# A change to a kernel

A Trainium2 kernel in raw Bass. Each change is traced through the code before it is run; then its result is given, and at the end why.

## The inputs

The reference program's inputs, by name, type and shape:

~~~text
x: float32 [8, 256, 512]
ctx_2048: float32 [8, 256, 512]
L0_xattn_Wh: float32 [4, 128, 128]
L0_xattn_wg_w: float32 [512, 512]
L0_xattn_wo_w: float32 [512, 512]
L0_xattn_gn_gamma: float32 [512]
L0_xattn_gn_beta: float32 [512]
L0_ffn_w1: float32 [1408, 512]
L0_ffn_w2: float32 [512, 1408]
L0_ffn_w3: float32 [1408, 512]
L1_xattn_Wi: float32 [1536, 16]
L1_xattn_bi: float32 [16]
L1_xattn_Wf: float32 [1536, 16]
L1_xattn_bf: float32 [16]
L1_xattn_ln_scale: float32 [512]
L1_ffn_norm_w: float32 [512]
L1_ffn_gate_w: float32 [32, 512]
L1_ffn_w13: float32 [32, 512, 512]
L1_ffn_w2: float32 [32, 256, 512]
L1_ffn_shared_gate_w: float32 [512, 256]
L1_ffn_shared_up_w: float32 [512, 256]
L1_ffn_shared_down_w: float32 [256, 512]
~~~

## The kernel

This version passes the check below. Parts that the changes do not touch are left out, as marked.

~~~python
from contextlib import ExitStack, contextmanager
import numpy as np
import concourse.bass as bass
from concourse import mybir
ALU = mybir.AluOpType
ACT = mybir.ActivationFunctionType
AX = mybir.AxisListType
F32 = mybir.dt.float32
F32R = mybir.dt.float32r
BF16 = mybir.dt.bfloat16
I32 = mybir.dt.int32
U32 = mybir.dt.uint32
ds = bass.ds
P = 128
B, S, D = 8, 256, 512
KD = D // P
CB = S // P
T = B * S
NT = T // P
LN_EPS = 1e-5
# ... lines 21 to 27 left out
NH = 16
DH = D // NH
HG = P // DH
NG = NH // HG
M_EPS = 1e-6
MASKED = -1e30
NE, TOPK, FI = 32, 4, 256
# ... lines 35 to 39 left out
class Steps:
    def __init__(self, eng, sem):
        self.eng, self.sem, self.n, self.base = eng, sem, 0, 0
    def did(self, ins):
        ins.then_inc(self.sem, 1)
        self.n += 1
    def settle(self):
        self.eng.wait_ge(self.sem, self.base + self.n)
    def then(self, ins):
        self.did(ins)
        self.settle()
    @contextmanager
    def loop(self, lo, hi, per):
        before = self.n
# ... lines 54 to 71 left out
    before = (r[:, None] < r[None, :]).astype(np.float32)
# ... lines 73 to 78 left out
def program(nc, a, out, upto=99):
    with ExitStack() as top:
        held = [ExitStack(), []]
        def sem(name):
            held[1].append(held[0].enter_context(nc.semaphore(name)))
            return held[1][-1]
# ... lines 85 to 97 left out
        def psum(st, name, shape, dt=F32):
            return st.enter_context(nc.psum_tensor(name, shape, dt))
        def sbuf(st, name, shape, dt=F32):
            return st.enter_context(nc.sbuf_tensor(name, shape, dt))
        x = sbuf(top, "x_res", [P, NT, D])
        ident = sbuf(top, "ident", [P, P])
        powers = sbuf(top, "powers", [P, 2])
# ... lines 105 to 112 left out
        with ExitStack() as st:
# ... lines 114 to 116 left out
            with ExitStack() as sr:
                retention(nc, sr, sem, sbuf, psum, a, x, x_rows, ctx_rows, ident, powers, tern, w_mean, raw, kt_d, vc_d, upto)
            if upto >= 2:
                bit_ffn(nc, st, sem, sbuf, psum, a, x, ident, powers, tern, w_mean, early)
        clear_semaphores()
        if upto >= 3:
            tail = Tail(front, sbuf)
            rows = Rows(nc, front, sem, sbuf)
            with ExitStack() as st:
                mlstm(nc, st, sem, sbuf, psum, scratch_dram, a, x, ident, powers, early, tail, rows, kt_d, vc_d, upto)
        if upto >= 4:
            with ExitStack() as st:
                experts(nc, st, sem, sbuf, psum, scratch_dram, y_d, a, x, ident, powers, early[2], early[3], tail, rows, out)
# ... lines 130 to 137 left out
class Norm:
    def __init__(self, nc, st, sem, sbuf, name, lanes):
        self.nc = nc
        self.st6 = sbuf(st, f"{name}_st6", [P, lanes, 6])
        self.mv = sbuf(st, f"{name}_mv", [P, lanes, 2])
        self.ve = sbuf(st, f"{name}_ve", [P, lanes])
        self.rstd = sbuf(st, f"{name}_rstd", [P, lanes])
        self.var_ready = sem(f"{name}_var_ready")
        self.rstd_ready = sem(f"{name}_rstd_ready")
    def stats(self, steps, sources, eps):
        for c, src in enumerate(sources):
            steps.did(self.nc.vector.bn_stats(self.st6[:, c, :], src))
        steps.settle()
        self.nc.vector.tensor_copy(self.ve[:, 0:1], self.st6[:, 0, 0:1])
        for c in range(len(sources)):
            steps.did(self.nc.vector.bn_aggr(self.mv[:, c, :], self.st6[:, c, :]))
        steps.settle()
        self.nc.vector.tensor_scalar(self.ve[:, 0:len(sources)], self.mv[:, 0:len(sources), 1], eps, None,
                                     ALU.add).then_inc(self.var_ready, 1)
    def power(self, pool, powers, n, lanes):
        pool.wait_ge(self.var_ready, n)
        self.nc.gpsimd.tensor_tensor(self.rstd[:, 0:lanes], self.ve[:, 0:lanes],
                                     powers[:, 0:1].to_broadcast([P, lanes]), ALU.pow).then_inc(self.rstd_ready, 1)
def retention(nc, st, sem, sbuf, psum, a, x, x_rows, ctx_rows, ident, powers, tern, w_mean, raw, kt_d, vc_d, upto):
# ... lines 162 to 175 left out
    def abs_sum(act, j, src):
        act.wait_ge(raw_in[j], 16)
        nc.scalar.activation(tern[names[j]][:], src[:], ACT.Abs, accum_out=rsum[:, j:j + 1]).then_inc(abs_done, 1)
    def mean(pool, steps, j):
# ... lines 180 to 183 left out
        nc.gpsimd.tensor_tensor(wrec[:, j:j + 1], m, powers[:, 1:2], ALU.pow).then_inc(mean_ready, 1)
# ... lines 185 to 202 left out
    with ExitStack() as sa:
# ... lines 204 to 211 left out
        xn = sbuf(sa, "xn", [P, CB, D])
# ... lines 213 to 217 left out
        norm = Norm(nc, sa, sem, sbuf, "ln0", CB)
# ... lines 219 to 263 left out
        def _(pool):
            steps = Steps(pool, pool_step)
            nc.gpsimd.memset(zeros[:], 0.0).then_inc(fill_done, 1)
            nc.gpsimd.memset(powers[:, 0:1], -0.5).then_inc(fill_done, 1)
            nc.gpsimd.memset(powers[:, 1:2], -1.0).then_inc(fill_done, 1)
# ... lines 269 to 277 left out
        def _(dve):
            steps = Steps(dve, dve_step)
            def normalise(b, i, u):
# ... lines 281 to 283 left out
                dve.wait_ge(norm.rstd_ready, b + 1)
                for c in range(CB):
                    nc.vector.tensor_scalar(xn[:, c, :], x[:, ds(CB * b + c, 1), :], norm.mv[:, c, 0:1],
                                            norm.rstd[:, c:c + 1], ALU.subtract, ALU.mult).then_inc(xn_ready, 1)
# ... lines 288 to 413 left out
    with ExitStack() as sb_:
# ... lines 415 to 424 left out
        norm = Norm(nc, sb_, sem, sbuf, "gn", CB)
# ... lines 426 to 441 left out
        def _(pool):
# ... lines 443 to 445 left out
            nc.gpsimd.tensor_tensor(wrec[:, 1:3], w_mean[:, 1:3], powers[:, 1:2].to_broadcast([P, 2]),
                                    ALU.pow).then_inc(mean_ready, 1)
# ... lines 448 to 511 left out
        def _(dve):
            steps = Steps(dve, dve_step)
            def normalise(b, between=None):
# ... lines 515 to 518 left out
                dve.wait_ge(norm.rstd_ready, b + 1)
                for c in range(CB):
                    nc.vector.tensor_scalar(y[:, c, :], o_bank[c][:], norm.mv[:, c, 0:1], norm.rstd[:, c:c + 1],
# ... lines 522 to 563 left out
def bit_ffn(nc, st, sem, sbuf, psum, a, x, ident, powers, tern, w_mean, early):
# ... lines 565 to 568 left out
    xn = sbuf(st, "f_xn", [P, D])
# ... lines 570 to 595 left out
    norm = Norm(nc, st, sem, sbuf, "ln1", 1)
# ... lines 597 to 630 left out
    def _(sp):
        wraw, bias, lns, future = early
        for k, n in enumerate(("Wi", "Wf")):
            sp.dma_start(wraw[:, :, k * NH:(k + 1) * NH],
                         a["L1_xattn_" + n].rearrange("(k p) n -> p k n", p=P)).then_inc(early_in, 16)
        for k, n in enumerate(("bi", "bf")):
            sp.dma_start(bias[k * NH:(k + 1) * NH, :],
# ... lines 638 to 643 left out
    def _(pool):
# ... lines 645 to 647 left out
        def scales(t, par):
            pool.wait_ge(xs_ready, t + 1)
            after(pool, u_used, t - 1)
            nc.gpsimd.tensor_tensor(d13[:, par], deq[:, par:par + 1].to_broadcast([P, 2]), w_mean[:, 0:2],
                                    ALU.mult).then_inc(d_ready, 1)
        def moments(t):
            norm.power(pool, powers, t + 1, 1)
            after(pool, xn_ready, t)
            nc.gpsimd.tensor_tensor(nmean[:], norm.mv[:, 0, 0:1], minus[:], ALU.mult).then_inc(nmean_ready, 1)
            pool.wait_ge(norm.rstd_ready, t + 1)
            pool.wait_ge(nmean_ready, t + 1)
            nc.gpsimd.tensor_tensor(nmr[:], nmean[:], norm.rstd[:, 0:1], ALU.mult).then_inc(nmr_ready, 1)
# ... lines 660 to 729 left out
    def _(act):
        def normal(t):
            act.wait_ge(nmr_ready, t + 1)
            after(act, xq_ready, t)
            nc.scalar.activation(xn[:], x[:, ds(t, 1), :].rearrange("p o d -> p (o d)"), ACT.Identity,
                                 bias=nmr[:], scale=norm.rstd[:, 0:1]).then_inc(xn_ready, 1)
        def grid_x(t):
            act.wait_ge(xs_ready, t + 1)
            act.wait_ge(xn_ready, t + 1)
            nc.scalar.activation(xn[:], xn[:], ACT.Identity, bias=round_up[:], scale=scl[:]).then_inc(xa_ready, 1)
# ... lines 740 to 789 left out
    def _(dve):
        steps = Steps(dve, dve_step)
        nc.vector.tensor_copy(identb[:], ident[:]).then_inc(idb_ready, 1)
        def spread(src, bigs, step, scale, ready):
            steps.then(nc.vector.tensor_reduce(bigs[:], src[:], AX.X, ALU.max, apply_absolute_value=True))
            steps.then(nc.vector.tensor_scalar(step, bigs[:], Q_EPS, 1.0 / 127.0, ALU.max, ALU.mult))
            nc.vector.reciprocal(scale[:], step).then_inc(ready, 1)
        def integers(dst, src, done):
            nc.vector.tensor_scalar(dst[:], src[:], ROUND, 127.0, ALU.subtract, ALU.min).then_inc(done, 1)
        def moments(t):
            after(dve, xn_ready, t)
            norm.stats(steps, [x[:, ds(t, 1), :]], LN_EPS)
        def spread_x(t, par):
# ... lines 803 to 805 left out
            spread(xn, big, deq[:, par:par + 1], scl, xs_ready)
        def integers_x(t):
            dve.wait_ge(xa_ready, t + 1)
            after(dve, xqt_ps, t)
            integers(xq, xn, xq_ready)
# ... lines 811 to 827 left out
        def tile(t, par):
            inner = not isinstance(t, int)
            if inner or t >= 2:
                steps.settle()
# ... lines 832 to 858 left out
        steps.settle()
# ... lines 860 to 862 left out
class Tail:
    W = DH + 1
    def __init__(self, st, sbuf):
        n = CB * NH
        self.all = sbuf(st, "tail", [P, 4096])
# ... lines 868 to 871 left out
        heads = lambda v: v.rearrange("p (c h e) -> p c h e", c=CB, h=NH)
        columns = lambda v: v.rearrange("p (c h) -> p c h", c=CB)
        self.raw, self.h, self.sq = heads(take(n * self.W)), heads(take(n * DH)), heads(take(n * DH))
        self.nrm, self.nrm2, self.var, self.rs, self.floor = (columns(take(n)) for _ in range(5))
        self.last_h = self.sq
        self.last_nrm, self.last_nrm2, self.last_var, self.last_rs = (columns(take(n)) for _ in range(4))
        self.gw = take(D)[0:NE]
class Rows:
    def __init__(self, nc, st, sem, sbuf):
        self.both = sbuf(st, "e_rows", [P, 4 * CB * D])
# ... lines 882 to 891 stand in the diff
    W = DH + 1
    WIDE = 3
    negm_d = scratch_dram("negm_d", [BH, S])
# ... lines 895 to 897 left out
    xn = sbuf(st, "m_xn", [P, CB, D])
    aq = rows.both[:, 0:2 * KD * S].rearrange("p (u k n) -> p u k n", u=2, k=KD)
    ak = rows.both[:, 2 * KD * S:].rearrange("p (u k n) -> p u k n", u=2, k=KD)
    gts = sbuf(st, "m_gts", [2 * NH, B, S])
# ... lines 902 to 907 left out
    nm = sbuf(st, "h_negm", [P, 2, NH, 3, P])
    gst = sbuf(st, "h_g", [P, 2, CB, NH])
    va = sbuf(st, "h_v", [P, 2, CB, NH + WIDE - 1, W])
    dm = sbuf(st, "h_d", [P, 2, HG, 3, P])
    cm = sbuf(st, "h_c", [P, 2, HG, 3 * P])
    hr = [sbuf(st, "h_raw", [P, CB, NH, W])[:], tail.raw]
    hb = tail.h
    sq, nrm, nrm2, var, rs = tail.sq, tail.nrm, tail.nrm2, tail.var, tail.rs
# ... lines 916 to 918 left out
    gbank = [t[:].rearrange("p c h w -> p (c h w)")[0:2 * NH, 0:S] for t in pvb]
# ... lines 920 to 925 left out
    q_stored = [sem(f"m_q_stored{u}") for u in range(2)]
# ... lines 927 to 934 left out
    (fills, dve_step, g_staged, v_staged, masked, d_ready, qk_ps, c_ready, pv_ps, h_sb, h_read, scaled,
     sq_ready, var_ready, rs_ready, factor_ready, pool_step) = (
        sem("h_" + n) for n in ("fills", "dve_step", "g_staged", "v_staged", "masked", "d_ready", "qk_ps",
                                "c_ready", "pv_ps", "h_sb", "h_read", "scaled", "sq_ready",
                                "var_ready", "rs_ready", "factor_ready", "pool_step"))
    block = st.enter_context(nc.Block())
    OPEN = 2
    HF = NH // 2
# ... lines 943 to 952 left out
    def part(n):
        return slice(BB * NH * n, BB * NH * (n + 1))
    @block.sync
    def _(sp):
# ... lines 957 to 959 left out
        def store_q(b):
            sp.wait_ge(xt_sb, 2 * b + 2)
            sp.dma_start(qt_d[b:b + 1].rearrange("b p n -> p (b n)"),
                         aq[:, b % 2].rearrange("p k n -> p (k n)")).then_inc(q_stored[b % 2], 16)
        def gate_rows(b):
            sp.wait_ge(g_sb, b + 1)
            for k, dst in enumerate((ig, fg)):
                sp.dma_start(dst[NH * b:NH * (b + 1), :], gts[NH * k:NH * (k + 1), b, :]).then_inc(rows_in[b // BB], 16)
# ... lines 968 to 973 left out
        def decay_rows(b, u, lo, hi):
            sp.dma_start(nm[:, u, lo:hi, 0:2, :].rearrange("p h c s -> p h (c s)"),
                         negm_d[ds(b * NH + lo, hi - lo), :].rearrange("(o h) s -> o h s", o=1)
# ... lines 977 to 987 left out
        for b in range(B - 1):
# ... lines 989 to 993 left out
            if b == 5:
                store_negm(0)
                sp.wait_ge(q_stored[0], 16)
# ... lines 997 to 1001 left out
        decay_rows(0, 0, HF, NH)
# ... lines 1003 to 1006 left out
        for u in range(2):
            sp.wait_ge(q_stored[u], 16 * (B // 2))
# ... lines 1009 to 1019 left out
        sp.dma_start(rows.nw[:], a["L1_ffn_norm_w"].rearrange("(o d) -> o d", o=1).partition_broadcast(P)
                     .rearrange("p o d -> p (o d)")).then_inc(rows.e_in, 16)
        sp.dma_start(tail.gw, a["L1_ffn_gate_w"]).then_inc(rows.e_in, 16)
    @block.gpsimd
    def _(pool):
        for b in range(B):
            norms[b % 2].power(pool, powers, b // 2 + 1, CB)
        steps = Steps(pool, pool_step)
        nc.gpsimd.memset(va[:], 1.0).then_inc(fills, 1)
        def weigh(b, u):
            pool.wait_ge(h_sb, NG * b + NG)
            nc.gpsimd.tensor_tensor(hb, hr[u][:, :, :, 0:DH],
                                    lns[:].rearrange("p (h e) -> p h e", e=DH).unsqueeze(1).to_broadcast([P, CB, NH, DH]),
                                    ALU.mult).then_inc(scaled, 1)
        def finish(b, u):
            weigh(b, u)
            pool.wait_ge(var_ready, OPEN + b + 1)
            nc.gpsimd.tensor_tensor(rs.rearrange("p c h -> p (c h)"), var.rearrange("p c h -> p (c h)"),
                                    powers[:, 0:1].to_broadcast([P, CB * NH]), ALU.pow).then_inc(rs_ready, 1)
            pool.wait_ge(rs_ready, OPEN + b + 1)
            nc.gpsimd.tensor_tensor(rs, rs, nrm, ALU.mult).then_inc(factor_ready, 1)
            pool.wait_ge(factor_ready, OPEN + b + 1)
            pool.wait_ge(scaled, OPEN + b + 1)
            steps.then(nc.gpsimd.tensor_tensor(hb, hb, rs.unsqueeze(3).to_broadcast([P, CB, NH, DH]), ALU.mult))
            mine = x[:, ds(CB * b, CB), :]
            steps.then(nc.gpsimd.tensor_tensor(mine, mine, hb.rearrange("p c h e -> p c (h e)"), ALU.add))
        for opened in (rs_ready, factor_ready, scaled):
            pool.sem_inc(opened, OPEN)
# ... lines 1048 to 1058 stand in the diff
        def queries(b):
            u = b % 2
            if b >= 2:
                act.wait_ge(q_stored[u], 16 * (b // 2))
# ... lines 1063 to 1078 left out
        def stage_g(b, m, u):
            after(act, c_ready, 2 * NG * (b - 1))
            nc.scalar.copy(gst[:, u], g_t[:, :, ds(b * NH, NH)]).then_inc(g_staged, 1)
        def stage_v(b, m, u):
            act.wait_ge(v_ld[u], 16 * m + 16)
            nc.scalar.copy(va[:, u, :, 0:NH, 0:DH], cx[:, u].rearrange("p c (h e) -> p c h e", e=DH)).then_inc(v_staged, 1)
# ... lines 1085 to 1095 left out
        def take(b, k, u):
            if k == 0:
                act.wait_ge(h_read, OPEN + b - 1)
                act.wait_ge(scaled, OPEN + b - 1)
            act.wait_ge(pv_ps, NG * b + k + 1)
            nc.scalar.copy(hr[u][:, :, HG * k:HG * (k + 1), :], pvb[k % 2][:, :, 0:HG, :]).then_inc(h_sb, 1)
        def square(b, u):
            act.wait_ge(h_sb, NG * b + NG)
            act.wait_ge(var_ready, OPEN + b)
            act.wait_ge(factor_ready, OPEN + b)
            nc.scalar.activation(nrm, hr[u][:, :, :, DH], ACT.Abs).then_inc(h_read, 1)
            nc.scalar.activation(sq, hr[u][:, :, :, 0:DH], ACT.Square).then_inc(sq_ready, 1)
        def batch(b, m, u, first=False, final=False):
            for k in range(NG):
                if k < NG - 1:
                    decays(b, k + 1, u)
                elif not final:
# ... lines 1113 to 1124 left out
            if not final:
# ... lines 1126 to 1135 left out
        stage_g(0, 0, 0)
        decays(0, 0, 0)
        gates(B - 1)
# ... lines 1139 to 1148 stand in the diff
        def turn(b):
            u = b % 2
            for c in range(CB):
# ... lines 1152 to 1154 left out
                for k in range(KD):
                    last = nc.tensor.transpose(qk[:, 2 * u + c, k * P:(k + 1) * P], xn[:, c, k * P:(k + 1) * P], ident[:])
# ... lines 1157 to 1179 left out
        def spread_rows():
# ... lines 1181 to 1183 left out
            for j in range(HG):
                last = nc.tensor.matmul(opening[:, j], ident[r, j:j + 1].to_broadcast([BH // 2, P]), negm[r, :], start=True, stop=True)
            last.then_inc(spread, 1)
        def scores(b, k, u):
            n = NG * b + k
            for j in range(HG):
                if j % HH == 0:
                    after(pe, c_ready, 2 * n - 1 + j // HH)
                r = slice(DH * j, DH * (j + 1))
# ... lines 1193 to 1235 left out
    def _(dve):
        gate_steps = Steps(dve, g_step)
        def moments(b):
            norms[b % 2].stats(a_steps, [x[:, CB * b + c, :] for c in range(CB)], LN_EPS)
        def normalise(b):
            norm = norms[b % 2]
            dve.wait_ge(norm.rstd_ready, b // 2 + 1)
            for c in range(CB):
                if b:
                    dve.wait_ge(xt_ps, 2 * (b - 1) + c + 1)
                nc.vector.tensor_scalar(xn[:, c, :], x[:, CB * b + c, :], norm.mv[:, c, 0:1],
                                        norm.rstd[:, c:c + 1], ALU.subtract, ALU.mult).then_inc(xn_ready, 1)
# ... lines 1248 to 1260 left out
        def floor_columns():
            nc.vector.tensor_scalar(floor_t, tg[:, 1], M_EPS, None, ALU.add).then_inc(t_sb, 1)
        steps = Steps(dve, dve_step)
        def mask(m, k, u):
            heads = slice(HG * k, HG * (k + 1))
            dve.wait_ge(rows_ld[u][k // 2], 16 * m + 16)
            nc.vector.tensor_tensor(nm[:, u, heads, 0::2, :], nm[:, u, heads, 0:2, :],
                                    later.unsqueeze(1).unsqueeze(1).to_broadcast([P, HG, 2, P]),
                                    ALU.add).then_inc(masked, 1)
        def first_mask():
            dve.wait_ge(spread, 1)
            nc.vector.tensor_copy(nm[:, 0, 0:HG, 1, :], opening[:, :, P:S])
            nc.vector.tensor_tensor(nm[:, 0, 0:HG, 0::2, :], opening.rearrange("p h (c s) -> p h c s", s=P),
                                    future[:].unsqueeze(1).unsqueeze(1).to_broadcast([P, HG, 2, P]),
                                    ALU.add).then_inc(masked, 1)
        def weigh(b, k):
# ... lines 1277 to 1279 left out
            for f in range(2):
                heads = slice(HH * f, HH * (f + 1))
                dve.wait_ge(qk_ps, 2 * n + f + 1)
                nc.vector.scalar_tensor_tensor(cm[:, k % 2, heads], qk[:, heads, 0:3 * P], float(DH) ** -0.5,
                                               dm[:, k % 2, heads].rearrange("p j c n -> p j (c n)"),
                                               ALU.mult, ALU.mult).then_inc(c_ready, 1)
        def norms_of(b):
            dve.wait_ge(h_read, OPEN + b + 1)
            steps.then(nc.vector.scalar_tensor_tensor(nrm, nrm, M_EPS, floor_t[:, :, ds(b * NH, NH)], ALU.add, ALU.max))
            steps.then(nc.vector.reciprocal(nrm, nrm))
        def variance(b):
            dve.wait_ge(sq_ready, b + 1)
            dve.wait_ge(rs_ready, OPEN + b)
            steps.did(nc.vector.tensor_reduce(var, sq, AX.X, ALU.add))
        def scale(b):
            steps.then(nc.vector.tensor_tensor(nrm2, nrm, nrm, ALU.mult))
            steps.then(nc.vector.scalar_tensor_tensor(var, var, 1.0 / DH, nrm2, ALU.mult, ALU.mult))
            nc.vector.tensor_scalar(var, var, M_EPS, None, ALU.add).then_inc(var_ready, 1)
        def first_rows():
            dve.wait_ge(g_ps, B)
            dve.wait_ge(q_stored[0], 16 * (B // 2))
            dve.wait_ge(rows.norm.rstd_ready, 1)
            for c in range(CB):
# ... lines 1303 to 1308 stand in the diff
                if k < NG - 2:
                    mask(m, k + 2, u)
                elif not final:
                    mask(m + u, k + 2 - NG, 1 - u)
                if k == 1 and not first:
                    norms_of(b - 1)
                if k == 2 and not first:
# ... lines 1316 to 1324 stand in the diff
                    gate_scan(1)
            if first:
                gate_columns(1)
# ... lines 1328 to 1343 left out
        dve.sem_inc(h_read, OPEN)
        dve.sem_inc(var_ready, OPEN)
        first_mask()
        mask(0, 1, 0)
# ... lines 1348 to 1364 stand in the diff
    route = lists[:, 0:2 * ROUTES].rearrange("p (n m) -> p n m", n=2)
    unit_tile, unit_col = (lists[:, j * ROUTES:(j + 1) * ROUTES] for j in (2, 3))
    at = [0]
    def dead_rows(size):
        at[0] += size
        return rows.both[:, at[0] - size:at[0]]
# ... lines 1371 to 1387 left out
            out=xg[q][s], out_offset=None, in_=r_d, in_offset=bass.IndirectOffsetOnAxis(ap=ix[q][:, s:s + 1], axis=0),
            bounds_check=T - 1, oob_is_err=False).then_inc(got[q][s], 16)
    def load_w2(eng, e, u):
# ... lines 1391 to 1399 stand in the diff
        gwt = sbuf(sr, "gate_wt", [P, KD, NE])
# ... lines 1401 to 1407 stand in the diff
        last_sq = gated[:].rearrange("p u f (a e) -> p (u f a) e", e=DH).rearrange("p (c h) e -> p c h e", c=CB)
        cst = sbuf(sr, "rt_cst", [P, C_ALL - C_BEF])
        beforeb = sbuf(sr, "rt_before", [P, P], BF16)
# ... lines 1411 to 1433 left out
        ohs = tail.all[:].bitcast(BF16).rearrange("p (q k c n) -> p q k c n", q=DEEP, k=TOPK, c=2)
# ... lines 1435 to 1464 left out
        zero_row = sbuf(sr, "rt_zero_row", [NE, D])
# ... lines 1466 to 1469 left out
        w_in, gwt_ps, gwt_sb, r_ps, rt_sb, l_ps, l_sb, g_ps, u_ps, sil_ready, av_ready, d_ps, added = (
            sem("e_" + n) for n in ("w_in", "gwt_ps", "gwt_sb", "r_ps", "rt_sb", "l_ps", "l_sb", "g_ps", "u_ps",
# ... lines 1472 to 1477 left out
        lost_ready, lost_ps, fills, w_ready, tab_ps, turn_ps, token_ready, turned_ready, same_ps, pos_taken = (
            sem("rt_" + n) for n in ("lost_ready", "lost_ps", "fills", "w_ready", "tab_ps", "turn_ps", "token_ready",
                                     "turned_ready", "same_ps", "pos_taken"))
        rest_out, rows_out, wts_out = sem("rt_rest_out"), sem("rt_rows_out"), sem("rt_wts_out")
        t_sq, t_var, t_scaled, t_rs, t_done, sixth = (
            sem("t_" + n) for n in ("sq", "var", "scaled", "rs", "done", "sixth"))
# ... lines 1484 to 1487 left out
        def _(sp):
# ... lines 1489 to 1493 left out
            for b in range(B):
                if b == 3:
                    sp.wait_ge(fills, 3)
                    for s in range(2):
                        sp.dma_start(y_d[s][T + P:, :], zero_row[:]).then_inc(rest_out, 16)
                sp.wait_ge(xl_ready, b + 1)
                sp.dma_start(token_rows(y_d[1], b), xl[:, b % 2]).then_inc(xl_out[b % 2], 16)
                sp.wait_ge(r_ready, b + 1)
# ... lines 1502 to 1518 left out
            for u in range(2):
                sp.wait_ge(xl_out[u], 16 * (B // 2))
        @block.gpsimd
# ... lines 1522 to 1531 stand in the diff
                                        ALU.mult).then_inc(t_scaled, 1)
            def tail_power(c):
                pool.wait_ge(t_var, 1)
                nc.gpsimd.tensor_tensor(tail.last_rs[:, c], tail.last_var[:, c], powers[:, 0:1].to_broadcast([P, NH]),
                                        ALU.pow).then_inc(t_rs, 1)
# ... lines 1537 to 1559 stand in the diff
            pool.wait_ge(r_ps, B)
            for u in range(2):
                pool.wait_ge(xl_out[u], 16 * (B // 2))
                pool.wait_ge(r_out[u], 16 * (B // 2))
            for q in range(2):
                for s in range(2):
                    nc.gpsimd.memset(xg[q][s], 0.0).then_inc(fills, 1)
            pool.wait_ge(fills, 7)
            pool.wait_ge(rows_out, 1)
            for q in range(2):
                pool.wait_ge(ix_ready, q + 1)
                pool.sem_inc(ticks, 1)
                for s in range(2):
# ... lines 1573 to 1584 stand in the diff
                    last = nc.scalar.copy(rt[:, :, S * b + c * P:S * b + (c + 1) * P],
                                          tbank[c][:].rearrange("p (k n) -> p k n", n=P))
                last.then_inc(rt_sb, 1)
            def silu(b):
# ... lines 1589 to 1592 left out
            def hot(t):
                q = t % DEEP
                act.wait_ge(hi_ready, t + 1)
                if t >= DEEP:
                    act.wait_ge(hot_used, t - DEEP + 1)
                nc.scalar.activation(ohs[:, q, :, 0, :], ohhi[:, t % HI_DEEP], ACT.Copy, scale=unit[:, 0:1])
# ... lines 1599 to 1606 stand in the diff
                if b == 2:
                    silu(0)
                if b == 4:
# ... lines 1610 to 1631 left out
        def _(pe):
# ... lines 1633 to 1635 left out
            pe.wait_ge(fills, 2)
            nc.tensor.matmul(tab[:].rearrange("p n m -> p (n m)"), zerob[:, 0:P], zerob[:], start=True, stop=False,
                             skip_group_check=True)
            def turn(b):
                pe.wait_ge(r_ready, b + 1)
# ... lines 1641 to 1750 left out
        def _(dve):
            steps = Steps(dve, dve_step)
            def tail_variance():
                own = tail.raw[:, :, :, DH]
                steps.then(nc.vector.scalar_tensor_tensor(tail.last_nrm, own, -1.0, own, ALU.mult, ALU.max))
                steps.then(nc.vector.scalar_tensor_tensor(tail.last_nrm, tail.last_nrm, M_EPS, tail.floor, ALU.add, ALU.max))
                steps.then(nc.vector.reciprocal(tail.last_nrm, tail.last_nrm))
                dve.wait_ge(t_sq, 1)
                steps.did(nc.vector.tensor_reduce(tail.last_var, last_sq, AX.X, ALU.add))
                steps.then(nc.vector.tensor_tensor(tail.last_nrm2, tail.last_nrm, tail.last_nrm, ALU.mult))
                steps.then(nc.vector.scalar_tensor_tensor(tail.last_var, tail.last_var, 1.0 / DH, tail.last_nrm2, ALU.mult, ALU.mult))
                nc.vector.tensor_scalar(tail.last_var, tail.last_var, M_EPS, None, ALU.add).then_inc(t_var, 1)
            def tail_add():
                dve.wait_ge(t_scaled, 1)
                dve.wait_ge(t_rs, CB)
                steps.then(nc.vector.tensor_tensor(tail.last_rs, tail.last_rs, tail.last_nrm, ALU.mult))
                steps.then(nc.vector.tensor_tensor(tail.last_h, tail.last_h, tail.last_rs.unsqueeze(3).to_broadcast([P, CB, NH, DH]), ALU.mult))
                last = x[:, CB * (B - 1):CB * B, :]
# ... lines 1769 to 1775 stand in the diff
                    dve.wait_ge(xl_out[b % 2], 16 * (b // 2))
                for c in range(CB):
# ... lines 1778 to 1793 stand in the diff
                dve.wait_ge(l_ps, b + 1)
                nc.vector.tensor_copy(logits[:, CB * b:CB * (b + 1), :],
                                      lbank[:, 0:CB * NE].rearrange("p (c n) -> p c n", n=NE)).then_inc(l_sb, 1)
# ... lines 1797 to 1808 left out
            for b in range(B):
                if b:
                    rows_of(b)
                if b + 1 < B:
                    normal(b + 1)
                if b == 0:
# ... lines 1815 to 1827 stand in the diff
                    tail_variance()
                if b == 3:
                    middle(0)
# ... lines 1831 to 1841 left out
            steps.settle()
# ... lines 1843 to 1848 left out
            steps.settle()
            for t in range(NT - CB, NT):
                steps.did(nc.vector.max_index(i8[:, t, :], m8[:, t, :], logits[:, t, :]))
            nc.vector.tensor_tensor(ex[:], logits[:], m8[:, :, 0:1].to_broadcast([P, NT, NE]),
                                    ALU.subtract).then_inc(ex_in, 1)
            steps.settle()
            steps.then(nc.vector.tensor_copy(ef[:], i8[:, :, 0:TOPK]))
            for k in range(TOPK):
                steps.did(nc.vector.tensor_tensor(oh[:, k], iota[:, 0:NE].unsqueeze(1).to_broadcast([P, NT, NE]),
                                                  ef[:, :, k:k + 1].to_broadcast([P, NT, NE]), ALU.is_equal))
            middle(2)
            steps.settle()
# ... lines 1861 to 1869 left out
            steps.then(nc.vector.reciprocal(es[:], es[:]))
            steps.did(nc.vector.memset(weights[:, :, NE:], 1.0))
            steps.then(nc.vector.tensor_tensor(weights[:, :, 0:NE], ex[:], es[:].unsqueeze(2).to_broadcast([P, NT, NE]), ALU.mult))
# ... lines 1873 to 1902 left out
            steps.did(nc.vector.tensor_copy(utile_w[:, 3], wcol[:].to_broadcast([P, P])))
# ... lines 1904 to 1906 left out
            steps.did(nc.vector.tensor_copy(utile_w[:, 0], first[:].to_broadcast([P, P])))
            steps.did(nc.vector.tensor_copy(utile_w[:, 2], spare[:].to_broadcast([P, P])))
            steps.did(nc.vector.tensor_scalar(unit2[:], unit[:], float(ROUTES), None, ALU.add))
            steps.then(nc.vector.tensor_copy(utile_w[:, 1], utile[:].to_broadcast([P, P])))
# ... lines 1911 to 1913 left out
            steps.then(nc.vector.scalar_tensor_tensor(pos[:], starts[:].unsqueeze(1).to_broadcast([P, NT, NE]), float(P),
# ... lines 1915 to 1919 left out
            for k0 in range(0, TOPK, 2):
                for k in range(k0, k0 + 2):
                    steps.did(nc.vector.tensor_tensor(prod[:, k - k0], oh[:, k], pos[:], ALU.mult))
                steps.settle()
                for k in range(k0, k0 + 2):
                    steps.did(nc.vector.tensor_reduce(pk[:, :, k], prod[:, k - k0], AX.X, ALU.add))
                steps.settle()
# ... lines 1927 to 1974 left out
            nc.vector.tensor_copy(final_row[:], turn_bank[:, P - 1:P].to_broadcast([P, P])).then_inc(turned_ready, 1)
# ... lines 1976 to 1983 left out
    with ExitStack() as se:
# ... lines 1985 to 1991 left out
        eo = [[tail.all[:, D * (2 * q + s):D * (2 * q + s + 1)] for s in range(2)] for q in range(2)]
# ... lines 1993 to 1997 left out
        EARLY = 6
# ... lines 1999 to 2004 left out
        slot_lo = tail.all[:, 5 * D:5 * D + 2 * P].rearrange("p (s m) -> p s m", s=2)
# ... lines 2006 to 2010 left out
        final = tail.all[:, 4 * D:5 * D]
        final_rows = [tail.all[0:NE, D * (6 + h):D * (7 + h)] for h in range(2)]
        four = tail.all[0:NE, 5 * D + 2 * P:5 * D + 3 * P].rearrange("p (g e) -> p g e", g=4)
# ... lines 2014 to 2024 left out
        OPEN = 2
# ... lines 2026 to 2035 left out
        def _(pool):
# ... lines 2037 to 2042 left out
            def scatter(r, q, s):
# ... lines 2044 to 2047 left out
                pool.wait_ge(eo_sb, OPEN + 2 * r + s + 1)
# ... lines 2049 to 2099 left out
        def _(pe):
# ... lines 2101 to 2115 left out
            def turn_act(i, s):
                pe.wait_ge(av_ready, OPEN + 2 * i + s + 1)
# ... lines 2118 to 2120 left out
            def down(i, s, e, between=None):
# ... lines 2122 to 2125 left out
                pe.wait_ge(eo_sb, OPEN + 2 * i + s - 1)
# ... lines 2127 to 2135 left out
            for opened in (xt_ps, at_ps, eo_ps):
                pe.sem_inc(opened, OPEN)
# ... lines 2138 to 2163 left out
            def add_slots(c, s):
                for t in range(c * R, (c + 1) * R):
                    rows = hot_early[:, t, :] if s == 0 and t < EARLY else hot[s][:, t, :]
                    nc.tensor.matmul(tile_of(t), rows, eop[s][0], start=s == 0, stop=False)
                    nc.tensor.matmul(tile_of(t), rows, eop[s][1], start=False, stop=False)
            def add_lost(c):
                for t in range(c * R, (c + 1) * R):
                    g = t % 4 * NE
                    last = nc.tensor.matmul(tile_of(t), lost_t[g:g + NE, t // 4, :], final[g:g + NE, :],
# ... lines 2173 to 2203 left out
        def _(act):
            def turned(i, q, s, first=False):
                j = 2 * i + s
                act.wait_ge(xt_ps, OPEN + j + 1)
                if not first:
                    act.wait_ge(av_ready, OPEN + j - 1)
                nc.scalar.copy(rw[:, s:s + 1], xg[q][s][:, ds(D + column_of(act, j), 1)]).then_inc(rw_ready, 1)
                nc.scalar.copy(xt[s][0][:], xbank[s].rearrange("p (k n) -> p k n", n=P)).then_inc(xt_hi, 1)
            def silu(i, s):
                act.wait_ge(h_ps, 2 * i + s + 1)
                act.wait_ge(av_ready, OPEN + 2 * i + s - 1)
                nc.scalar.activation(gs[s], hbank[s][:, 0:FI], ACT.Silu).then_inc(gs_ready, 1)
            def turned_act(i, s):
                act.wait_ge(at_ps, OPEN + 2 * i + s + 1)
                act.wait_ge(eo_ps, OPEN + 2 * i + s - 1)
# ... lines 2219 to 2225 left out
            act.sem_inc(eo_sb, OPEN)
# ... lines 2227 to 2231 left out
            def round_of(i, q, more=True, before=None):
# ... lines 2233 to 2240 left out
                for s in range(2):
                    act.wait_ge(eo_ps, OPEN + 2 * i + s + 1)
# ... lines 2243 to 2257 left out
        def _(dve):
# ... lines 2259 to 2276 left out
            def at_first_unit(j, code):
                with dve.If(code < (NE - 2) * STRIDE):
                    with dve.If(code % STRIDE == 0):
                        dve.wait_ge(eo_ps, OPEN + j - 1)
                        split(code // STRIDE + 2)
            def gated(i, s):
                dve.wait_ge(gs_ready, 2 * i + s + 1)
                dve.wait_ge(at_ps, OPEN + 2 * i + s - 1)
# ... lines 2285 to 2336 left out
            dve.sem_inc(av_ready, OPEN)
# ... lines 2338 to 2362 left out
            nc.vector.tensor_copy(final, last_bank).then_inc(final_ready, 1)
# ... lines 2364 to 2386 left out
~~~

## The check

Each version is built for the chip and then run in the instruction-level simulator with its race detector on. The run must end, and the outputs must be finite and agree with the reference within bounds. A version can fail by a data race, a semaphore race, a deadlock, NaN or inf, wrong values, a read of memory that it has not written, or a refusal by the build. The simulator fills memory that was never written with NaN and refuses most reads of bytes that still belong to an earlier tile.

## Change 1, to the kernel above

~~~diff
--- before.py
+++ after.py
@@ -882,10 +882,25 @@
         self.xl, self.r = (self.both[:, 2 * CB * D * j:2 * CB * D * (j + 1)].rearrange("p (u c d) -> p u c d", u=2, c=CB)
                            for j in range(2))
         self.nw = sbuf(st, "norm_w", [P, D])
-        self.ms, self.me, self.rr = (sbuf(st, "e_" + n, [P, CB]) for n in ("ms", "me", "rr"))
+        self.nc = nc
+        self.inverse = sbuf(st, "e_inverse", [P, CB])
+        self.me, self.rr = (sbuf(st, "e_" + n, [P, 2, CB]) for n in ("me", "rr"))
         self.norm = Norm(nc, st, sem, sbuf, "ln3", CB)
-        self.e_in, self.xl_ready, self.ms_ready, self.me_ready, self.rr_ready, self.r_ready = (
-            sem("e_" + n) for n in ("in", "xl_ready", "ms_ready", "me_ready", "rr_ready", "r_ready"))
+        self.e_in, self.xl_ready, self.me_ready, self.rr_ready, self.r_ready = (
+            sem("e_" + n) for n in ("in", "xl_ready", "me_ready", "rr_ready", "r_ready"))
+    def stats(self, dve, steps, b, sources):
+        self.norm.stats(steps, sources, LN_EPS)
+        dve.wait_ge(self.norm.var_ready, b + 1)
+        steps.then(self.nc.vector.reciprocal(self.inverse[:], self.norm.ve[:]))
+        for c in range(CB):
+            last = self.nc.vector.tensor_scalar(self.me[:, b % 2, c:c + 1], self.inverse[:, c:c + 1], self.norm.mv[:, c, 1:2], M_EPS,
+                                                ALU.mult, ALU.add)
+        last.then_inc(self.me_ready, 1)
+    def powers_of(self, pool, powers, b):
+        self.norm.power(pool, powers, b + 1, CB)
+        pool.wait_ge(self.me_ready, b + 1)
+        self.nc.gpsimd.tensor_tensor(self.rr[:, b % 2], self.me[:, b % 2], powers[:, 0:1].to_broadcast([P, CB]),
+                                     ALU.pow).then_inc(self.rr_ready, 1)
 def mlstm(nc, st, sem, sbuf, psum, scratch_dram, a, x, ident, powers, early, tail, rows, kt_d, vc_d, upto):
     BH = B * NH
     BB = B // 2
@@ -1048,11 +1063,11 @@
         with steps.loop(0, B // 2 - 1, 4) as i:
             for u in range(2):
                 finish(2 * i + u, u)
-        rows.norm.power(pool, powers, 1, CB)
+        rows.powers_of(pool, powers, 0)
         weigh(B - 2, 0)
-        pool.wait_ge(rows.me_ready, 1)
-        nc.gpsimd.tensor_tensor(rows.rr[:], rows.me[:], powers[:, 0:1].to_broadcast([P, CB]), ALU.pow).then_inc(rows.rr_ready, 1)
-        rows.norm.power(pool, powers, 2, CB)
+        pool.wait_ge(var_ready, OPEN + B - 1)
+        nc.gpsimd.tensor_tensor(rs[:, 0], var[:, 0], powers[:, 0:1].to_broadcast([P, NH]), ALU.pow).then_inc(rs_ready, 1)
+        rows.powers_of(pool, powers, 1)
     @block.scalar
     def _(act):
         steps = Steps(act, soft_step)
@@ -1139,10 +1154,6 @@
         act.wait_ge(fills, 1)
         stage_v(0, 0, 0)
         batches(act.Fori, lambda *v: batch(*v, first=True), batch, lambda *v: batch(*v, final=True))
-        act.wait_ge(rows.xl_ready, 1)
-        for c in range(CB):
-            nc.scalar.activation(xn[:, c, :], rows.xl[:, 0, c, :], ACT.Square,
-                                 accum_out=rows.ms[:, c:c + 1]).then_inc(rows.ms_ready, 1)
         take(B - 1, NG - 1, 1)
     @block.tensor
     def _(pe):
@@ -1303,6 +1314,14 @@
                 last = nc.vector.tensor_scalar(rows.xl[:, 0, c, :], x[:, c, :], rows.norm.mv[:, c, 0:1],
                                                rows.norm.rstd[:, c:c + 1], ALU.subtract, ALU.mult)
             last.then_inc(rows.xl_ready, 1)
+            dve.wait_ge(rows.xl_ready, 1)
+            dve.wait_ge(rows.rr_ready, 1)
+            dve.wait_ge(rows.e_in, 32)
+            dve.wait_ge(q_stored[1], 16 * (B // 2))
+            for c in range(CB):
+                last = nc.vector.scalar_tensor_tensor(rows.r[:, 0, c, :], rows.xl[:, 0, c, :], rows.rr[:, 0, c:c + 1], rows.nw[:],
+                                                      ALU.mult, ALU.mult)
+            last.then_inc(rows.r_ready, 1)
         def batch(b, m, u, first=False, final=False):
             for k in range(NG):
                 weigh(b, k)
@@ -1316,9 +1335,7 @@
                     variance(b - 1)
                 if final and k == 1:
                     dve.wait_ge(pool_step, 2)
-                    rows.norm.stats(steps, [x[:, c, :] for c in range(CB)], LN_EPS)
-                if final and k == 3:
-                    first_rows()
+                    rows.stats(dve, steps, 0, [x[:, c, :] for c in range(CB)])
                 if k == 3 and not first:
                     scale(b - 1)
                 if first and k == 2:
@@ -1348,17 +1365,9 @@
         batches(lambda lo, hi: steps.loop(lo, hi, 10), lambda *v: batch(*v, first=True), batch,
                 lambda *v: batch(*v, final=True))
         nc.vector.tensor_copy(tail.floor, floor_t[:, :, (B - 1) * NH:B * NH])
+        first_rows()
         dve.wait_ge(pool_step, 4)
-        rows.norm.stats(steps, [x[:, CB + c, :] for c in range(CB)], LN_EPS)
-        dve.wait_ge(rows.ms_ready, CB)
-        nc.vector.tensor_scalar(rows.me[:], rows.ms[:], 1.0 / D, M_EPS, ALU.mult, ALU.add).then_inc(rows.me_ready, 1)
-        dve.wait_ge(rows.rr_ready, 1)
-        dve.wait_ge(rows.e_in, 32)
-        dve.wait_ge(q_stored[1], 16 * (B // 2))
-        for c in range(CB):
-            last = nc.vector.scalar_tensor_tensor(rows.r[:, 0, c, :], rows.xl[:, 0, c, :], rows.rr[:, c:c + 1], rows.nw[:],
-                                                  ALU.mult, ALU.mult)
-        last.then_inc(rows.r_ready, 1)
+        rows.stats(dve, steps, 1, [x[:, CB + c, :] for c in range(CB)])
 def experts(nc, st, sem, sbuf, psum, scratch_dram, y_d, a, x, ident, powers, lns, count_row, tail, rows, out):
     r_d = scratch_dram("r_d", [T, D + NE + 1])
     lists = rows.nw[:].bitcast(I32)
@@ -1391,9 +1400,8 @@
         eng.dma_start(w2[:, u], a["L1_ffn_w2"][ds(e, 1)].rearrange("e (k p) f -> p (e k) f", p=P)).then_inc(w2_in[u], 16)
     with ExitStack() as sr:
         logits = sbuf(sr, "logits", [P, NT, NE])
-        xl, r, nw, ms, me, rr = rows.xl, rows.r, rows.nw, rows.ms, rows.me, rows.rr
-        norm, e_in, xl_ready, ms_ready, me_ready, rr_ready, r_ready = (
-            rows.norm, rows.e_in, rows.xl_ready, rows.ms_ready, rows.me_ready, rows.rr_ready, rows.r_ready)
+        xl, r, nw, rr, norm = rows.xl, rows.r, rows.nw, rows.rr, rows.norm
+        xl_ready, rr_ready, r_ready = rows.xl_ready, rows.rr_ready, rows.r_ready
         lost = sbuf(sr, "rt_lost", [P, NT, NE])
         prod = sbuf(sr, "rt_prod", [P, 2, NT, NE])
         gw = tail.gw
@@ -1401,7 +1409,6 @@
         sg = sbuf(sr, "sh_gate", [P, KD, FI])
         su = sbuf(sr, "sh_up", [P, KD, FI])
         sd = sbuf(sr, "sh_down", [P, KI, D])
-        sq = prod[:, 0].rearrange("p t e -> p (t e)")
         rt = sbuf(sr, "e_rt", [P, KD, T])
         gsil = sbuf(sr, "e_gsil", [P, KI, S])
         gated = sbuf(sr, "e_av", [P, 2, KI, S])
@@ -1522,10 +1529,6 @@
         def _(pool):
             nc.gpsimd.memset(onesb[:], 1.0).then_inc(fills, 1)
             nc.gpsimd.memset(zerob[:], 0.0).then_inc(fills, 1)
-            nc.gpsimd.memset(zero_row[:], 0.0).then_inc(fills, 1)
-            def mean_square(b):
-                pool.wait_ge(me_ready, b + 1)
-                nc.gpsimd.tensor_tensor(rr[:], me[:], powers[:, 0:1].to_broadcast([P, CB]), ALU.pow).then_inc(rr_ready, 1)
             def tail_scale():
                 nc.gpsimd.tensor_tensor(tail.last_h, tail.raw[:, :, :, 0:DH],
                                         lns[:].rearrange("p (h e) -> p h e", e=DH).unsqueeze(1).to_broadcast([P, CB, NH, DH]),
@@ -1537,23 +1540,24 @@
             six = Steps(pool, sixth)
             def sixth_power(c):
                 six.did(nc.gpsimd.tensor_tensor(tail.rs[:, c], tail.var[:, c], powers[:, 0:1].to_broadcast([P, NH]), ALU.pow))
+            def sixth_product():
+                six.settle()
+                six.then(nc.gpsimd.tensor_tensor(tail.rs, tail.rs, tail.nrm, ALU.mult))
+                six.did(nc.gpsimd.tensor_tensor(tail.h, tail.h, tail.rs.unsqueeze(3).to_broadcast([P, CB, NH, DH]), ALU.mult))
             def sixth_sum():
                 six.settle()
-                six.then(nc.gpsimd.tensor_tensor(tail.rs, tail.rs, tail.nrm, ALU.mult))
-                six.then(nc.gpsimd.tensor_tensor(tail.h, tail.h, tail.rs.unsqueeze(3).to_broadcast([P, CB, NH, DH]), ALU.mult))
                 mine = x[:, CB * (B - 2):CB * (B - 1), :]
                 six.did(nc.gpsimd.tensor_tensor(mine, mine, tail.h.rearrange("p c h e -> p c (h e)"), ALU.add))
-            for b in range(B):
-                if b:
-                    mean_square(b)
-                if b + 2 < B:
-                    norm.power(pool, powers, b + 3, CB)
-                if b < 2:
-                    sixth_power(b)
+            sixth_power(1)
+            for b in range(B - 2):
+                rows.powers_of(pool, powers, b + 2)
+                if b == 0:
+                    sixth_product()
                 if b == 1:
+                    sixth_sum()
+                    nc.gpsimd.memset(zero_row[:], 0.0).then_inc(fills, 1)
+                if b == 2:
                     tail_scale()
-                if b == 2:
-                    sixth_sum()
                 if b in (3, 4):
                     tail_power(b - 3)
             pool.wait_ge(r_ready, B)
@@ -1573,12 +1577,6 @@
                     gather(pool, q, s)
         @block.scalar
         def _(act):
-            def squares(b):
-                act.wait_ge(xl_ready, b + 1)
-                for c in range(CB):
-                    if b or c:
-                        act.wait_ge(ms_ready, CB * b + c)
-                    nc.scalar.activation(sq, xl[:, b % 2, c, :], ACT.Square, accum_out=ms[:, c:c + 1]).then_inc(ms_ready, 1)
             def turned(b):
                 act.wait_ge(r_ps, b + 1)
                 for c in range(CB):
@@ -1599,8 +1597,6 @@
                 nc.scalar.activation(ohs[:, q, :, 1, :], ohhi[:, t % HI_DEEP], ACT.Copy,
                                      scale=float(t - NT)).then_inc(hot_ready, 1)
             for b in range(B):
-                if b + 1 < B:
-                    squares(b + 1)
                 turned(b)
                 if b == 0:
                     nc.scalar.activation(last_sq, tail.raw[:, :, :, 0:DH], ACT.Square).then_inc(t_sq, 1)
@@ -1769,7 +1765,7 @@
                 nc.vector.tensor_tensor(last, last, tail.last_h.rearrange("p c h e -> p c (h e)"), ALU.add).then_inc(t_done, 1)
                 dve.wait_ge(t_done, 1)
             def moments(b):
-                norm.stats(steps, [x[:, CB * b + c, :] for c in range(CB)], LN_EPS)
+                rows.stats(dve, steps, b, [x[:, CB * b + c, :] for c in range(CB)])
             def normal(b):
                 dve.wait_ge(norm.rstd_ready, b + 1)
                 if b >= 2:
@@ -1778,16 +1774,14 @@
                     last = nc.vector.tensor_scalar(xl[:, b % 2, c, :], x[:, CB * b + c, :], norm.mv[:, c, 0:1],
                                                    norm.rstd[:, c:c + 1], ALU.subtract, ALU.mult)
                 last.then_inc(xl_ready, 1)
-            def mean_square(b):
-                dve.wait_ge(ms_ready, CB * b + CB)
-                nc.vector.tensor_scalar(me[:], ms[:], 1.0 / D, M_EPS, ALU.mult, ALU.add).then_inc(me_ready, 1)
             def rows_of(b):
+                dve.wait_ge(xl_ready, b + 1)
                 dve.wait_ge(rr_ready, b + 1)
                 if b >= 2:
                     dve.wait_ge(r_out[b % 2], 16 * (b // 2))
                     dve.wait_ge(r_ps, b - 1)
                 for c in range(CB):
-                    last = nc.vector.scalar_tensor_tensor(r[:, b % 2, c, :], xl[:, b % 2, c, :], rr[:, c:c + 1], nw[:],
+                    last = nc.vector.scalar_tensor_tensor(r[:, b % 2, c, :], xl[:, b % 2, c, :], rr[:, b % 2, c:c + 1], nw[:],
                                                           ALU.mult, ALU.mult)
                 last.then_inc(r_ready, 1)
             def take(b):
@@ -1815,13 +1809,11 @@
                     dve.wait_ge(gwt_ps, 1)
                     nc.vector.tensor_copy(gwt[:], lbank[:, 0:KD * NE].rearrange("p (k n) -> p k n", n=NE)).then_inc(gwt_sb, 1)
                 if b == 4:
-                    dve.wait_ge(sixth, 5)
+                    dve.wait_ge(sixth, 4)
                 if b == 5:
                     tail_add()
                 if b + 2 < B:
                     moments(b + 2)
-                if b + 1 < B:
-                    mean_square(b + 1)
                 if b:
                     take(b - 1)
                 if b == 1:
~~~

### Trace

1. The hunks, in order.
 - Rows: `ms` and `ms_ready` go. `inverse` [P,CB] is new, and `me`, `rr` become [P,2,CB]. New `stats` and `powers_of`.
 - mlstm pool: `powers_of(0)`, `weigh(B-2,0)`, a new pow into `rs[:, 0]`, `powers_of(1)`.
 - mlstm ACT: the squares into `xn` go.
 - `first_rows`: also writes `rows.r[:, 0]`.
 - mlstm DVE: `rows.stats` for b=0 in the final batch at k==1. `first_rows` moves after the batches, followed by stats for b=1.
 - experts names: `ms`, `me`, `e_in`, `sq`, `ms_ready`, `me_ready` go.
 - experts pool: `zero_row` memset moved, sixth chain split, loop runs over B-2.
 - experts ACT: `squares` goes.
 - experts DVE: `moments` uses `rows.stats`, `mean_square` goes, `rows_of` waits `xl_ready` and reads `rr[:, b % 2]`, and `sixth` is awaited at 4.

2. Arithmetic. `xl` is (x-mean)·(var+eps)^-0.5, so its mean square is var/(var+eps). The new `me` is `inverse * mv[:, c, 1:2] + M_EPS`, and `inverse` is 1/ve with ve = var + LN_EPS. Column 1 of `mv` is the one `Norm.stats` adds eps to, so it is the variance. This matches the old `ms/D + M_EPS` up to rounding.

3. Operands of `stats`. `inverse[:]` and `norm.ve[:]` are both [P,2], and ve is fully written with two sources. `me[:, b%2, c:c+1]` and `inverse[:, c:c+1]` are [P,1], and the pointer scalar `mv[:, c, 1:2]` is [P,1] fp32. All lie in SBUF, starting at partition 0. The pool pow reads `me[:, b%2]` [P,2] and never PSUM. Legal. Growth is 16 bytes per partition (24 to 40), so no space sum is needed.

4. Same-engine read after write in `stats`. The Trainium skill (VectorE page) warns that DVE order alone does not protect this. ve to reciprocal: `dve.wait_ge(self.norm.var_ready, b + 1)` closes it, given the counts. mlstm b=0 wants 1 and b=1 wants 2. experts b=2..7 want 3..8. One increment per call, so the counts match. reciprocal to `inverse`: `steps.then` settles. `mv`: the settle after `bn_aggr` inside `Norm.stats`.

5. Does the extra `steps.then` upset the count 10 in `steps.loop(lo, hi, 10)`? In mlstm `rows.stats` runs only under `final` and after the batches, outside the loop, and settle follows `base + n`. Unaffected.

6. Can stats(b+2) overwrite ve or `me[b%2]` while the pool still reads them? In experts trip b, `rows_of(b)` waits `rr_ready` b+1, so the `me` read for b is finished. `normal(b+1)` waits `rstd_ready` b+2, so the ve read for b+1 is finished. `moments(b+2)` comes after both. Trip 0 has no `rows_of`, but `first_rows` waited `rr_ready` 1. In mlstm stats(1) comes after `first_rows` waited `rstd_ready` 1. Closed.

7. Pool writing `rr[b%2]` for b+2 against the DVE read in `rows_of(b)`: the pool waits `me_ready` b+3, incremented by a DVE instruction behind that read. The Trainium skill calls the VectorE queue strict FIFO, and settles lie between. The write of `rstd` sits behind `var_ready` b+3, after `normal(b+1)`. Closed.

8. `first_rows` writing r. `rows.r[:, 0]` is columns 2048:3072 of `both`, the first half of `ak`. The old r write stood behind `ms_ready`, which is now gone. Is a reader of `ak` left open? `first_rows` follows the whole final batch, whose weigh(7,3) waits `qk_ps` at 2·31+2 = 64, the last scores. It also waits `g_ps` B and both `q_stored` at 64. The PV products read `cm` and `va`. A late reader is therefore closed for PE scores, gates and the stores. xl at 0:1024 covers `aq[0]`, and it is written later than before. RAW on xl, rr and nw: `xl_ready` 1, `rr_ready` 1, `e_in` 32.

9. Deadlock in mlstm. DVE at final k==1 produces `var_ready` 1 and `me_ready` 1, so pool `powers_of(0)` passes. weigh(6) waits `h_sb` 28, from ACT in batch 6 and at k==0 of batch 7. Then `var_ready` (h_) must reach 2+8-1 = 9. OPEN gives 2, and scale(0..6) gives 7, the last at k==3 of batch 7. Does that scale depend on the pool? variance(6) needs `rs_ready` 8 = 2 plus finish(0..5); it was reached before. ACT take(7,0) needs `scaled` 8, also from finish(5). `first_rows` needs only powers_of(0), and stats(1) then feeds powers_of(1). No cycle.

10. The new pow reads `var[:, 0]` after `var_ready` 9. No later variance touches var in mlstm. `rs` was last read by finish(5), which `steps.then` settled. The ninth `rs_ready` increment comes after variance(6) passed its wait at 8, because 9 on `var_ready` lies behind it. No semaphore race.

11. `tail.rs[:, 0]` crosses into experts, where only `sixth` is settled. Is the write complete there? `tail.h` from weigh and `tail.raw` from ACT's last `take` cross the same block end to other uses without a named wait, raw even between engines. The printed structure relies on the end of a Block for these, and the new write joins them.

12. Sixth chain. power(1) gives 1. `sixth_product` settles at 1, the rs product gives 2 and waits, and the h product gives 3. `sixth_sum` settles at 3 and the sum gives 4. DVE at b==4 waits 4, then takes moments(6) on chunk 6. The total agrees, and each link is waited.

13. Pool and DVE in experts. Pool trips 0..5 do powers 2..7, and moments(2..7) run at DVE trips 0..5. Trip 0: normal(1) uses `rstd_ready` 2 from mlstm. Trip 1: rows_of(1) uses `xl_ready` 2 and `rr_ready` 2, normal(2) uses `rstd_ready` 3 from pool trip 0. Trip 4: `sixth` 4 comes at pool trip 1. Trip 5: `tail_add` needs `t_scaled` (pool trip 2) and `t_rs` 2 (pool trips 3, 4, behind moments(6) at DVE trip 4). `t_var` comes from DVE trip 1. It then makes moments(7), which pool trip 5 awaits. Trip 7: rows_of(7) needs `rr_ready` 8, which is 2+6. No cycle.

14. `fills`: onesb 1, zerob 2 (PE waits 2), zero_row 3 at pool trip 1, four `xg` memsets to 7. SP waits 3 at b==3. The memset needs only moments(3) at DVE trip 1, whose normal(2) waits `xl_out[0]` 16 from SP trip 0. All on one queue, so no ambiguity.

15. Removed ACT squares. They held xl against `normal`; now only DVE, SP and the `rows_of` reader remain, with the `xl_out` wait kept. `rows_of` gained `xl_ready` b+1 in place of the chain through `ms_ready`. ACT `last_sq` reads `tail.raw` from the earlier block. `sq` only aliased `prod`. Whether an omitted line still names `e_in` or `me` cannot be seen; the printed uses are all converted.

16. Forecast: nothing found fails. The riskiest new access is the pool's `rs[:, 0]` pow, closed by `pool.wait_ge(var_ready, OPEN + B - 1)` on its input and by the block end towards `sixth_product`. Next is the earlier write of `rows.r[:, 0]`, closed by the last `qk_ps` wait and the `q_stored` waits. A pass is expected; the rest of the doubt lies in the omitted lines.

Verdict before the run: it passes the check (chance of passing: 85 in 100).

### Result

The version passed the check. It also gave the right result on a Trainium2 chip.

## Why change 1 passed

A near version failed with a data race:

~~~text
RaceCondition: Single-core race (core 0)
READ(e_rows) without proper synchronization with prior op WRITE(e_rows) which is DVE instruction #845, but this READ is only synchronized with DVE instructions through #841.
Prior Instruction I-5604 : DVE TensorScalarPtr wait:S[e_xl_out1]>=48 out=[dt.float32@e_rows_set+1024:[[4096, 128], [1, 512]]] in=[dt.float32@x_res_set+7168:[[8192, 128], [1, 512]], dt.float32@ln3_mv_set:[[4, 128], [1, 1]], dt.float32@ln3_rstd_set:[[2, 128], [1, 1]]] op0=AluOpType.subtract reverse0=False op1=AluOpType.mult reverse1=False apply_transpose=False is_tensor_scalar_addr=False is_scalar_tensor_tensor=False is_tensor_tensor_scan=False negate_second_output=False 
[cut]
~~~

From that version to this one:

~~~diff
--- before.py
+++ after.py
@@ -1776,4 +1776,5 @@
                 last.then_inc(xl_ready, 1)
             def rows_of(b):
+                dve.wait_ge(xl_ready, b + 1)
                 dve.wait_ge(rr_ready, b + 1)
                 if b >= 2:
~~~

The easiest place to break is a read after write on one engine: `normal` writes `xl[:, b % 2]` and `rows_of` reads it, both on VectorE. In the passing kernel `mean_square` waited `ms_ready` at `CB * b + CB`. ACT raised that only after `act.wait_ge(xl_ready, b + 1)`, so the wait implied that `xl` had landed. The change removes `squares` and that wait.

`rr_ready` cannot replace it. Its eighth increment follows `moments(7)` in trip 5, while `normal(7)` is issued in trip 6. No `moments(8)` follows to settle behind `normal(7)`. The added `dve.wait_ge(xl_ready, b + 1)` wants 8 in trip 7, which `normal(7)` itself supplies.

The near version lacks that line. Its message fits: I-5604 reads `x_res` at 7168 = 14 * 512, waits `e_xl_out1` >= 48 and writes `e_rows` at 1024, so it is `normal(7)` with c = 0. The READ is likely the first one in `rows_of(7)`, ordered only through #841 against write #845.

The rule comes from the message, and the Trainium skill (VectorE page) also says the DRAIN does not make such a read safe. That page adds that one intervening DVE op removed the staleness measured, so harm on a chip from the missing line is not run.

The trace in hindsight. The forecast was right. Step 15 decided it: it names `xl_ready` b+1 as standing "in place of the chain through `ms_ready`". It did not show why trip 7 needs it, and step 16 ranked other accesses as riskiest.

Step 12 is false in "moments(6) on chunk 6": the call reads chunks 12 and 13 (`CB * b + c`).

Step 8 on what PV reads, step 9 on "from ACT in batch 6" and step 15 on leftover names rested on left-out lines. Step 11 rested on a guess about the Block's end. The pass settles, for the checker, the names and the `rs[:, 0]` and `rows.r[:, 0]` orderings; the chip run shows a right result only.

To carry over. When a change removes a detour through another engine, check whether its semaphore also ordered a write and a later read on the same engine. Test the last trip, where no following `moments` call supplies a settle.
